# A change to a kernel

A Trainium2 kernel in Tile for eight cores. Each change is traced through the code before it is run; then its result is given, and at the end why.

## The inputs

From the reference program:

~~~python
kernel_name = 'mk_recurrent_d1_jaxref_r8_9c4b99'
~~~

The reference program's inputs, by name, type and shape, before any split over the cores:

~~~text
L0_attn_u: bfloat16 [2, 1024, 512]
L0_attn_Lambda_ri: bfloat16 [64, 2]
L0_attn_p_ri: bfloat16 [64, 2]
L0_attn_q_ri: bfloat16 [64, 2]
L0_attn_Vc_ri: bfloat16 [64, 64, 2]
L0_attn_Ct_ri: bfloat16 [1, 64, 2]
L0_attn_Bp: bfloat16 [64, 1]
L0_attn_D: bfloat16 [1]
L0_attn_log_step: bfloat16 [1]
L0_ffn_w1: bfloat16 [1376, 512]
L0_ffn_w3: bfloat16 [1376, 512]
L0_ffn_w2: bfloat16 [512, 1376]
L0_ffn_lora_A1: bfloat16 [16, 512]
L0_ffn_lora_B1: bfloat16 [1376, 16]
L0_ffn_lora_A3: bfloat16 [16, 512]
L0_ffn_lora_B3: bfloat16 [1376, 16]
L0_ffn_lora_A2: bfloat16 [16, 1376]
L0_ffn_lora_B2: bfloat16 [512, 16]
~~~

## The kernel

This version passes the check below.

~~~python
import math
import ml_dtypes
import numpy as np
import concourse.bass as bass
import concourse.tile as tile
from concourse import mybir
from concourse.libnrt import (
    PhysicalAddress,
    get_dma_mask_from_physical,
    logical_to_physical_core_id,
)
F32 = mybir.dt.float32
BF16 = mybir.dt.bfloat16
ALU = mybir.AluOpType
ACTF = mybir.ActivationFunctionType
AX = mybir.AxisListType
ENG = mybir.EngineType
DIM, HID, R, NST, L = 512, 1376, 16, 64, 512
U32 = mybir.dt.uint32
SEG = 172
NWARM = 9
GROUP = [list(range(8))]
def input_shard_spec():
    return {"L0_attn_u": ("core_a", ("core_b", "hbm"), None)}
def _tables():
    l = np.arange(L)
    al = np.pi * l / L
    c, sn = np.cos(al), np.sin(al)
    c[L // 2] = 0.0
    cs = np.stack([c, sn]).reshape(2, 2, L // 2).transpose(1, 0, 2)
    cs = np.repeat(cs.reshape(2, L), 64, axis=0).astype(np.float32)
    r = np.arange(128)[:, None, None]
    u = np.arange(4)[None, ::-1, None]
    k = np.arange(4)[None, None, :]
    w = np.exp(1j * np.pi * (128 * k + r) / L) * np.exp(1j * np.pi * k * u / 2)
    w = w * np.exp(2j * np.pi * r * u / L) / L
    wre = np.stack([w.real, -w.imag], axis=-1)
    wim = np.stack([w.imag, w.real], axis=-1)
    wz = np.concatenate([wre, wim], axis=1).reshape(128, 64)
    cr = np.cos(np.pi * (128 * np.arange(4)[None, :] + np.arange(128)[:, None]) / L)
    ph = 2 * np.pi * np.arange(128)[:, None] * np.arange(128)[None, ::-1] / 128
    two = np.zeros((128, 128))
    two[0:64] = np.tile(np.eye(64), (1, 2))
    tab = np.concatenate([cr, wz, two], axis=1).astype(np.float32)
    dft = np.concatenate([np.cos(ph), -np.sin(ph)], axis=1).astype(np.float32)
    return tuple(np.ascontiguousarray(a) for a in (tab, dft, cs))
def kernel(tc: tile.TileContext, ins: dict, outs: list) -> None:
    nc = tc.nc
    V, S, G, PE = nc.vector, nc.scalar, nc.gpsimd, nc.tensor
    x_d = ins["L0_attn_u"][0]
    out_d = outs[0].rearrange("b t d -> (b t) d")
    w1, w3, w2 = ins["L0_ffn_w1"], ins["L0_ffn_w3"], ins["L0_ffn_w2"]
    eye = np.eye(128)
    tab_n, dft_n, cs_n = _tables()
    tab_d = nc.inline_tensor(tab_n, name="tab_r")
    dft_d = nc.inline_tensor(dft_n, name="tab_dft")
    cs_d = nc.inline_tensor(cs_n, name="tab_cs")
    id_d = nc.inline_tensor(
        np.concatenate([eye, eye[::-1]], axis=1).astype(ml_dtypes.bfloat16), name="tab_id"
    )
    kpad = nc.dram_tensor("kpad", [1, 128 + L], BF16)
    with (
        tc.sbuf_pool(name="keep", bufs=1) as kp,
        tc.sbuf_pool(name="work", bufs=3) as wk,
        tc.psum_pool(name="ph", bufs=2) as ph,
        tc.psum_pool(name="po", bufs=1) as po,
        tc.psum_pool(name="pt", bufs=2) as pt,
    ):
        def dap(t, off, ap):
            v = t[tuple([slice(0, 1)] + [slice(None)] * (len(t.shape) - 1))]
            return bass.AP(tensor=v.tensor, offset=v.offset + off, ap=ap)
        x = kp.tile([128, 2, DIM], BF16, name="x")
        idj = kp.tile([128, 256], BF16, name="idj")
        ident = idj[:, 0:128]
        x1 = [kp.tile([128, 8, 256], BF16, name=f"x1_{t}") for t in range(2)]
        x1.append(kp.tile([128, 4, 256], BF16, name="x1_2"))
        x3 = [kp.tile([128, 8, 256], BF16, name=f"x3_{t}") for t in range(2)]
        x3.append(kp.tile([128, 4, 256], BF16, name="x3_2"))
        xr = kp.tile([128, 4, 256], BF16, name="xr")
        x2 = kp.tile([128, 17, 348], BF16, name="x2")
        aa = kp.tile([128, DIM], BF16, name="aa")
        bs = [kp.tile([32, 4, 2, 4, R], BF16, name=f"bs{i}") for i in range(2)]
        bl = [kp.tile([44, 8, R], BF16, name=f"bl{i}") for i in range(2)]
        bb = kp.tile([32, 5, 4, 2, 2, 32], BF16, name="bb")
        br = kp.tile([64, 8, 2, 2, 32], BF16, name="br")
        b2 = kp.tile([128, 4, R], BF16, name="b2")
        prm = kp.tile([NST, 4, 2], BF16, name="prm")
        vc = kp.tile([NST, NST, 2], BF16, name="vc")
        bp = kp.tile([NST, NST], BF16, name="bp")
        ls = kp.tile([NST, 1], BF16, name="ls")
        dsk = kp.tile([1, 1], BF16, name="dsk")
        tab = kp.tile([128, 196], F32, name="tab")
        dft = kp.tile([128, 256], F32, name="dft")
        cs = kp.tile([128, L], F32, name="cs")
        def ldw(eng, xt, w, t):
            for n in range(2):
                for a2 in range(2):
                    p = 64 * n + 32 * a2
                    if t < 2:
                        src = dap(w, (2 * t + n) * DIM + 256 * a2,
                                  [[4 * DIM, 32], [SEG * DIM, 8], [1, 256]])
                    else:
                        src = dap(w, (SEG * n + 128) * DIM + 256 * a2,
                                  [[DIM, 32], [2 * SEG * DIM, 4], [1, 256]])
                    eng.dma_start(out=xt[p : p + 32], in_=src)
        def late(i):
            G.dma_start(
                out=bl[i][:], in_=dap(ins[LB[i]], 128 * R, [[R, 44], [SEG * R, 8], [1, R]])
            )
        LB = ("L0_ffn_lora_B1", "L0_ffn_lora_B3")
        mh = kp.tile([128, 1], F32, name="mh")
        zer = kp.tile([128, 1], F32, name="zer")
        wz = kp.tile([128, 512], BF16, name="wz")
        zro = kp.tile([1, 128], BF16, name="zro")
        xn = kp.tile([128, 2, DIM], BF16, name="xn")
        xnT = [kp.tile([128, 4, 256], BF16, name=f"xnT{i}") for i in range(2)]
        xnS = kp.tile([128, 4, 256], BF16, name="xnS")
        low = kp.tile([128, 2, 256], BF16, name="low")
        lowt = kp.tile([128, 2, 256], F32, name="lowt")
        mk2 = kp.tile([128, 2], F32, name="mk2")
        aT = kp.tile([128, 4, 128], BF16, name="aT")
        bT = kp.tile([128, 6, 128], BF16, name="bT")
        gT = kp.tile([128, 6, 2, 256], BF16, name="gT")
        y1 = [kp.tile([128, 4, 4, 32, 2], BF16, name=f"y1_{t}") for t in range(5)]
        y3 = [kp.tile([128, 4, 4, 32, 2], BF16, name=f"y3_{t}") for t in range(5)]
        yr = kp.tile([128, 4, 4, 32, 2], BF16, name="yr")
        y2f = kp.tile([128, 2, 2, 17, 32, 2], BF16, name="y2f")
        y2b = kp.tile([128, 3, 17, 32], BF16, name="y2b")
        b2x = kp.tile([128, 4, 4, 32], BF16, name="b2x")
        b2T = kp.tile([128, DIM], BF16, name="b2T")
        s_sb = kp.tile([128, 2, L], BF16, name="s_sb")
        low2 = kp.tile([128, 256], BF16, name="low2")
        ops = [po.tile([128, DIM], F32, name=f"op{t}") for t in range(2)]
        order = tc.manual_schedule()
        order.__enter__()
        nc.sync.dma_start(out=x[:, 0, :], in_=x_d[0:128, :])
        S.dma_start(out=x[:, 1, :], in_=x_d[128:256, :])
        nc.sync.dma_start(out=idj[:], in_=id_d[:, :])
        V.memset(zer[:], 0.0)
        V.memset(wz[:], 0.0)
        V.memset(mh[:], -0.5)
        V.memset(mk2[:], 0.0)
        for i in range(2):
            for n in range(2):
                V.memset(mk2[64 * n + 32 * i : 64 * n + 32 * i + 32, i : i + 1], 2.0)
        V.memset(bb[:], 0.0)
        G.memset(aa[0:64], 0.0)
        SY = nc.sync
        ldw(SY, x1[0], w1, 0)
        ldw(SY, x3[0], w3, 0)
        for i, nm in enumerate(("L0_ffn_lora_A1", "L0_ffn_lora_A3")):
            SY.dma_start(out=aa[32 * i : 32 * i + R, :], in_=ins[nm][:, :])
        for i in range(2):
            SY.dma_start(
                out=bs[i][:].rearrange("j a n t r -> j (a n) (t r)"),
                in_=dap(ins[LB[i]], 0, [[4 * R, 32], [SEG * R, 8], [1, 4 * R]]),
            )
        ldw(SY, x1[1], w1, 1)
        ldw(SY, x3[1], w3, 1)
        SY.dma_start(out=tab[:], in_=tab_d[:, :])
        SY.dma_start(out=cs[:], in_=cs_d[:, :])
        def ldp(i, nm):
            G.dma_start(out=prm[:, i, :], in_=dap(ins["L0_attn_" + nm], 0, [[2, NST], [1, 2]]))
        ldp(0, "Lambda_ri")
        ldp(1, "p_ri")
        ldp(2, "Ct_ri")
        S.activation(out=zro[:], in_=wz[0:1, 0:128], func=ACTF.Silu)
        S.copy(out=xr[:].rearrange("p a d -> p (a d)")[:, 0:512], in_=wz[:])
        S.copy(out=xr[:].rearrange("p a d -> p (a d)")[:, 512:1024], in_=wz[:])
        S.copy(out=bT[:, 5], in_=wz[:, 0:128])
        S.copy(out=x2[:, 16, 0:348], in_=wz[:, 0:348])
        brf = br[:].rearrange("p a b c d -> p (a b c d)")
        for h in range(2):
            S.copy(out=brf[:, 512 * h : 512 * h + 512], in_=wz[0:64, :])
        S.copy(out=x2[:, 0:16, 344:348], in_=wz[:, 0:64].rearrange("p (a d) -> p a d", d=4))
        def ld2(a):
            SY.dma_start(
                out=x2[32 * a : 32 * a + 32, 0:16, 0:344],
                in_=w2[:, 344 * a : 344 * (a + 1)].rearrange("(b j) o -> j b o", j=32),
            )
        ld2(0)
        ldw(SY, x1[2], w1, 2)
        ld2(1)
        ldw(SY, x3[2], w3, 2)
        ld2(2)
        for a in range(4):
            SY.dma_start(
                out=x2[32 * a : 32 * a + R, 16, 0:344],
                in_=ins["L0_ffn_lora_A2"][:, 344 * a : 344 * (a + 1)],
            )
        ld2(3)
        SY.dma_start(out=dft[:], in_=dft_d[:, :])
        for i, w in enumerate((w1, w3)):
            for a2 in range(2):
                for n in range(2):
                    p = 64 * i + 32 * a2 + 16 * n
                    SY.dma_start(
                        out=xr[p : p + 12],
                        in_=dap(w, (SEG * n + 160) * DIM + 256 * a2,
                                [[DIM, 12], [2 * SEG * DIM, 4], [1, 256]]),
                    )
        def warm(k, n):
            for i in range(k):
                PE.matmul(ops[0][:, 0:n], lhsT=wz[:, 0:128], rhs=wz[:, 0:n], start=True, stop=True)
        warm(8, 512)
        mvs, rss, ves = [], [], []
        for t in range(2):
            mvs.append(wk.tile([128, 2], F32, name="mv"))
            rss.append(wk.tile([128, 1], F32, name="rs"))
            ves.append(wk.tile([128, 1], F32, name="ve"))
        def stats(t):
            st = wk.tile([128, 6], F32, name="st")
            V.bn_stats(out=st[:], in_=x[:, t, :])
            return st
        def rstd(t, st):
            V.bn_aggr(out=mvs[t][:], in_=st[:])
            V.tensor_scalar_add(out=ves[t][:], in0=mvs[t][:, 1:2], scalar1=1e-5)
            G.tensor_tensor(out=rss[t][:], in0=ves[t][:], in1=mh[:], op=ALU.pow)
        def norm(t):
            V.tensor_scalar(
                out=xn[:, t, :], in0=x[:, t, :], scalar1=mvs[t][:, 0:1], scalar2=rss[t][:],
                op0=ALU.subtract, op1=ALU.mult,
            )
        rstd(0, stats(0))
        G.dma_start(out=vc[:], in_=ins["L0_attn_Vc_ri"][:, :, :])
        st1 = stats(1)
        norm(0)
        rstd(1, st1)
        norm(1)
        def flip(y, xt):
            V.transpose(
                y[:].rearrange("p q a j e -> p q a (j e)").bitcast(U32),
                xt.bitcast(U32).rearrange("p a (i q) -> p q a i", q=4),
            )
        def fl(y, xs, u):
            flip(y[u], xs[u // 2][:, slice(u % 2, 8, 2) if u < 4 else slice(0, 4), :])
        G.dma_start(out=bp[:], in_=dap(ins["L0_attn_Bp"], 0, [[0, NST], [1, NST]]))
        ldp(3, "q_ri")
        G.dma_start(out=ls[:], in_=dap(ins["L0_attn_log_step"], 0, [[0, NST], [1, 1]]))
        G.dma_start(out=dsk[:], in_=dap(ins["L0_attn_D"], 0, [[1, 1], [1, 1]]))
        T2 = [slice(0, 128), slice(128, 256)]
        FT = slice(0, 256)
        tps = []
        for t in range(2):
            for h in range(2):
                pool, nm = (ph, "hp") if t and h else (pt, "tp")
                tp = pool.tile([128, 4, 128], BF16, name=nm)
                tps.append(tp)
                for k in range(4):
                    for n in range(2):
                        PE.transpose(
                            tp[64 * n : 64 * n + 64, k, :], xn[:, t, 4 * h + k : DIM : 8], ident
                        )
            for h in range(2):
                S.copy(out=xnT[h][:, :, T2[t]], in_=tps[2 * t + h][:])
        fl(y1, x1, 0)
        fl(y3, x3, 0)
        s4 = S4(nc, kp, pt, prm, vc, bp, ls, dsk, cs, tab, dft, kpad, idj[:, 128:256])
        s4.vb()
        S.copy(out=aa[64:128], in_=aa[0:64])
        fl(y1, x1, 1)
        fl(y3, x3, 1)
        s4.params()
        def mk_aT():
            ap = pt.tile([128, 4, 128], BF16, name="tp")
            for k in range(4):
                for n in range(2):
                    PE.transpose(ap[64 * n : 64 * n + 64, k, :], aa[:, 4 * n + k : DIM : 8], ident)
            S.copy(out=aT[:], in_=ap[:])
        def mk_bT():
            tp = pt.tile([128, 4, 128], BF16, name="tp")
            for g in range(4):
                for a in range(4):
                    PE.transpose(
                        tp[:, g, 32 * a : 32 * a + 32],
                        bb[:, g, a].rearrange("j n i r -> j (n i r)"), idj[0:32, 0:32],
                    )
            S.copy(out=bT[:, 0:4], in_=tp[:])
        def mk_bT2():
            tp = pt.tile([128, 128], BF16, name="tp")
            tr = pt.tile([128, 128], BF16, name="tp")
            for a in range(4):
                PE.transpose(
                    tp[:, 32 * a : 32 * a + 32],
                    bb[:, 4, a].rearrange("j n i r -> j (n i r)"), idj[0:32, 0:32],
                )
            for m in range(8):
                PE.transpose(
                    tr[:, 16 * m : 16 * m + 12],
                    br[32:44, m].rearrange("j n i r -> j (n i r)"), idj[32:44, 32:44],
                )
            S.copy(out=bT[:, 4], in_=tp[:])
            S.copy(
                out=bT[:, 5].rearrange("p (m j) -> p m j", j=16)[:, :, 0:12],
                in_=tr[:].rearrange("p (m j) -> p m j", j=16)[:, :, 0:12],
            )
        def mk_low():
            lps = [pt.tile([128, 256], F32, name="tp") for _ in range(2)]
            for k in range(4):
                for n in range(2):
                    q = slice(64 * n, 64 * n + 64)
                    PE.matmul(
                        lps[n][:], lhsT=aT[q, k, :], rhs=xnT[n][q, k, :], start=k == 0, stop=k == 3,
                        tile_position=(64 * n, 0),
                    )
            for i in range(2):
                S.mul(out=lowt[:, i], in_=lps[0][:], mul=mk2[:, i : i + 1])
            def fin():
                for i in range(2):
                    V.scalar_tensor_tensor(
                        out=low[:, i], in0=lps[1][:], scalar=mk2[:, i : i + 1], in1=lowt[:, i],
                        op0=ALU.mult, op1=ALU.add,
                    )
            return fin
        def main(hp, y, i, ts=FT, st=None):
            st = i == 0 if st is None else st
            for k in range(8):
                for n in range(2):
                    q = slice(64 * n, 64 * n + 64)
                    PE.matmul(
                        hp[:, n, i, ts], lhsT=y[q, k // 2, :, :, k % 2].rearrange("p a j -> p (a j)"),
                        rhs=xnT[k // 4][q, k % 4, ts], start=k == 0 and st, stop=False, tile_position=(64 * n, 0),
                        skip_group_check=True,
                    )
        def lora(hp, g, n, i, m, ts):
            p = slice(64 * n, 64 * n + 64)
            PE.matmul(
                hp[:, n, m, ts], lhsT=bT[p, 2 * (g % 2) + g // 2 if g < 4 else g, :], rhs=low[p, i, ts], start=False, stop=True,
                tile_position=(64 * n, 0), skip_group_check=True,
            )
        def acts(hp, u, ts, e):
            sg = wk.tile([128, 2, 256], BF16, name="sg")
            h3 = wk.tile([128, 2, 256], BF16, name="h3")
            if u < 5:
                S.activation(out=sg[:, :, ts], in_=hp[:, :, 0, ts], func=ACTF.Silu)
                S.copy(out=h3[:, :, ts], in_=hp[:, :, 1, ts])
                return lambda: e.tensor_tensor(
                    out=gT[:, u, :, ts], in0=h3[:, :, ts], in1=sg[:, :, ts], op=ALU.mult
                )
            S.activation(out=sg[:, 0, ts], in_=hp[:, 0, 0, ts], func=ACTF.Silu)
            return lambda: V.tensor_tensor(
                out=gT[:, 5, 0, ts], in0=hp[:, 1, 0, ts], in1=sg[:, 0, ts], op=ALU.mult
            )
        hps = {}
        def loras(u, ts=FT, e=V):
            hp = hps[u]
            if u < 5:
                for i in range(2):
                    for n in range(2):
                        lora(hp, u, n, i, i, ts)
            else:
                for n in range(2):
                    lora(hp, u, n, n, 0, ts)
            return acts(hp, u, ts, e)
        def new(u):
            hps[u] = ph.tile([128, 2, 2, 256], F32, name="hp")
        def xns(t):
            tp = pt.tile([128, 4, 128], BF16, name="tp")
            for k in range(4):
                PE.transpose(tp[:, k, :], xn[:, t, 128 * k : 128 * k + 128], ident)
            S.copy(out=xnS[:, :, t * 128 : (t + 1) * 128], in_=tp[:])
        xf = x2[:].bitcast(U32)
        def flip2(v, k):
            V.transpose(
                y2f[:, v, k].rearrange("p b j e -> p b (j e)").bitcast(U32),
                xf[:, :, 86 * v + k : 86 * v + k + 64 : 2],
            )
        new(0)
        main(hps[0], y1[0], 0, T2[0])
        main(hps[0], y3[0], 1, T2[0])
        main(hps[0], y1[0], 0, T2[1], False)
        main(hps[0], y3[0], 1, T2[1])
        mk_aT()
        for i in range(2):
            for n in range(2):
                S.copy(
                    out=bb[:, 0:4, :, n, i, 0:R],
                    in_=bs[i][:].rearrange("j a v (h n) r -> j n (v h) a r", n=2)[:, n],
                )
        mlow = mk_low()
        mk_bT()
        xf = x2[:].bitcast(U32)
        def flip2(v, k):
            V.transpose(
                y2f[:, v, k].rearrange("p b j e -> p b (j e)").bitcast(U32),
                xf[:, :, 86 * v + k : 86 * v + k + 64 : 2],
            )
        new(1)
        main(hps[1], y1[1], 0)
        s4.replicate()
        main(hps[1], y3[1], 1)
        fl(y1, x1, 2)
        fl(y1, x1, 3)
        fl(y3, x3, 2)
        fl(y3, x3, 3)
        mlow()
        s4.grid_a()
        m0 = loras(0)
        s4.square()
        m1 = loras(1, e=G)
        fl(y1, x1, 4)
        m0()
        s4.grid_b()
        fl(y3, x3, 4)
        s4.grid_c()
        G.dma_start(out=kpad[0:1, L : L + 128], in_=zro[:])
        for i in range(2):
            late(i)
        G.dma_start(out=b2[:], in_=ins["L0_ffn_lora_B2"].rearrange("(p k) r -> p k r", k=4))
        G.memset(b2x[:], 0.0)
        m1()
        for i in range(2):
            G.tensor_copy(
                out=bb[:, 4, :, :, i, 0:R], in_=bl[i][0:32].rearrange("j (a n) r -> j a n r", n=2)
            )
            G.tensor_copy(out=br[32:44, :, i, i, 0:R], in_=bl[i][32:44])
        G.tensor_scalar(
            out=b2x[:, :, :, 0:R], in0=b2[:].unsqueeze(2).broadcast_to([128, 4, 4, R]),
            scalar1=2.0, scalar2=None, op0=ALU.mult,
        )
        new(2)
        main(hps[2], y1[2], 0)
        xns(0)
        main(hps[2], y3[2], 1)
        m2 = loras(2, e=G)
        m2()
        new(3)
        main(hps[3], y1[3], 0)
        s4.kernel_a()
        main(hps[3], y3[3], 1)
        m3 = loras(3, e=G)
        xns(1)
        mk_bT2()
        new(4)
        main(hps[4], y1[4], 0)
        main(hps[4], y3[4], 1)
        m4 = loras(4)
        m3()
        flip2(0, 0)
        flip2(1, 0)
        s4.chain()
        flip2(0, 1)
        m4()
        flip2(1, 1)
        flip(yr, xr[:])
        new(5)
        s4.kernel_b()
        main(hps[5], yr, 0)
        m5 = loras(5)
        for n in range(2):
            V.transpose(y2b[:, n], x2[:, :, SEG * n + 128 : SEG * n + 160])
        rem = x2[:, :, 160:176]
        aps = [list(d) for d in rem.ap]
        m5()
        V.transpose(
            y2b[:, 2].rearrange("p b (n s) -> p b n s", n=2),
            bass.AP(tensor=rem.tensor, offset=rem.offset, ap=aps[:2] + [[SEG, 2]] + aps[2:]),
        )
        tp = pt.tile([128, 4, 128], BF16, name="tp")
        for k in range(4):
            PE.transpose(tp[:, k, :], b2x[:, k].rearrange("p c r -> p (c r)"), ident)
        S.copy(out=b2T[:].rearrange("p (f k) -> p k f", k=4), in_=tp[:])
        def w2c(g, n):
            if g < 4:
                return y2f[:, g % 2, g // 2, :, :, n]
            return y2b[:, n if g == 4 else 2]
        chunks = [(g, n) for g in range(5) for n in range(2)] + [(5, 0)]
        pieces = [(0, 0, 512), (1, 0, 256), (1, 256, 384), (1, 384, 512)]
        fin = [kp.tile([128, c1 - c0], BF16, name=f"fin{i}") for i, (t, c0, c1) in enumerate(pieces)]
        def conv(t):
            spt = pt.tile([128, L], F32, name="tp")
            for m in range(4):
                PE.matmul(
                    spt[:, 128 * m :], lhsT=xnS[:, m, T2[t]],
                    rhs=s4.hrev[:, L - 1 : 128 * m - 1 if m else None : -1],
                    start=m == 0, stop=m == 3, skip_group_check=True,
                )
            S.copy(out=s_sb[:, t, :], in_=spt[:])
        def down_low(t):
            l2 = pt.tile([128, 128], F32, name="tp")
            for i, (g, n) in enumerate(chunks):
                q = 32 * (i % 4)
                PE.matmul(
                    l2[q : q + 32, :], lhsT=w2c(g, n)[:, 16, :], rhs=gT[:, g, n, T2[t]],
                    start=i < 4, stop=i > 6, tile_position=(0, q),
                )
            V.tensor_copy(out=low2[:, T2[t]], in_=l2[:])
        def down(pc):
            t, c0, c1 = pieces[pc]
            op = ops[t][:, c0:c1]
            for i, (g, n) in enumerate(chunks):
                PE.matmul(
                    op, lhsT=gT[:, g, n, T2[t]], rhs=w2c(g, n)[:, c0 // 32 : c1 // 32, :],
                    start=i == 0, stop=False,
                )
            if c0 == 0 and t == 0:
                down_low(t)
                conv(t)
            PE.matmul(op, lhsT=low2[:, T2[t]], rhs=b2T[:, c0:c1], start=False, stop=True)
            sg2 = wk.tile([128, DIM], BF16, name="sg2")
            n = c1 - c0
            S.activation(out=sg2[:, 0:n], in_=op, func=ACTF.Silu)
            pr = wk.tile([128, DIM], BF16, name="pr")
            def tail():
                V.tensor_tensor(
                    out=pr[:, 0:n], in0=sg2[:, 0:n], in1=s_sb[:, t, c0:c1], op=ALU.mult
                )
                V.tensor_tensor(out=fin[pc][:], in0=pr[:, 0:n], in1=x[:, t, c0:c1], op=ALU.add)
            return tail
        down(0)()
        conv(1)
        down_low(1)
        for pc in range(1, len(pieces)):
            down(pc)()
        order.__exit__(None, None, None)
        res = [kp.tile([128, 8, c1 - c0], BF16, name=f"res{i}") for i, (t, c0, c1) in enumerate(pieces)]
        shared = [r[:] for r in res]
        with tc.collective(replica_groups=GROUP, shared_outs=shared, sems=len(pieces)) as cc:
            for arm in tc.SwitchCoreId([ENG.Pool, ENG.SP]):
                rank = arm.logical % 8
                base = arm.logical - rank
                phys = [
                    logical_to_physical_core_id(base + r, arm.node_id_4, trn_type="TRN2")
                    for r in range(8)
                ]
                masks = [get_dma_mask_from_physical(phys[r], phys[0]) for r in range(8)]
                if rank == 0:
                    cc.wait_entry_barrier(synchronizes=shared)
                    ov = out_d.rearrange("(r t p) d -> t p r d", t=2, p=128)
                    for i, (t, c0, c1) in enumerate(pieces):
                        nc.sync.dma_start(out=ov[t][:, 0, c0:c1], in_=fin[i][:])
                        n = sum(bin(masks[r]).count("1") for r in range(1, 8))
                        cc.wait_inc(cc.sems[i], n, acquire=[res[i][:]])
                        nc.sync.dma_start(out=ov[t][:, 1:8, c0:c1], in_=res[i][:, 1:8, :])
                else:
                    pa = PhysicalAddress.from_phys(phys[0], node_id=arm.node_id_4)
                    for i in range(len(pieces)):
                        cc.remote_dma(
                            res[i][:, rank, :], fin[i][:], remote_sem=cc.sems[i],
                            pid=pa.pnc, routing_id=pa.rid, dma_engine_mask=masks[rank],
                        )
class S4:
    def __init__(self, nc, kp, pt, prm, vc, bp, ls, dsk, cst, tab, dft, kpad, anti):
        self.__dict__.update(
            nc=nc, kp=kp, pt=pt, prm=prm, vc=vc, bp=bp, ls=ls, dsk=dsk, cst=cst, tab=tab,
            dft=dft, kpad=kpad, anti=anti,
        )
    def vb(self):
        nc, kp = self.nc, self.kp
        T = self.T = kp.tile([NST, 2, 2], F32, name="s4T")
        vb = kp.tile([NST, 2, NST], F32, name="vb")
        nc.gpsimd.tensor_tensor(
            out=vb[:], in0=self.vc[:].rearrange("p m c -> p c m"),
            in1=self.bp[:].unsqueeze(1).broadcast_to([NST, 2, NST]), op=ALU.mult,
        )
        self.red = lambda: nc.vector.reduce_sum(out=T[:, 0, :], in_=vb[:], axis=AX.X)
    def params(self):
        self.red()
        nc, kp = self.nc, self.kp
        V, G, S = nc.vector, nc.gpsimd, nc.scalar
        one = kp.tile([NST, 1], F32, name="c_e")
        G.memset(one[:], math.e)
        par = self.par = kp.tile([NST, 27], F32, name="par")
        nls = kp.tile([NST, 1], F32, name="nls")
        sig = par[:, 26:27]
        pf = kp.tile([NST, 4, 2], F32, name="pf")
        T = self.T
        Q = kp.tile([NST, 2, 2], F32, name="s4Q")
        G.tensor_copy(out=pf[:], in_=self.prm[:])
        G.tensor_copy(out=T[:, 1, :], in_=pf[:, 1, :])
        G.tensor_scalar(out=nls[:], in0=self.ls[:], scalar1=-1.0, scalar2=None, op0=ALU.mult)
        G.tensor_tensor(out=sig, in0=one[:], in1=nls[:], op=ALU.pow)
        G.tensor_scalar(out=sig, in0=sig, scalar1=2.0, scalar2=None, op0=ALU.mult)
        G.tensor_scalar(out=par[:, 24:25], in0=pf[:, 0, 0:1], scalar1=-1.0, scalar2=None, op0=ALU.mult)
        G.tensor_copy(out=par[:, 25:26], in_=pf[:, 0, 1:2])
        G.tensor_copy(out=Q[:, :, 0], in_=T[:, :, 1])
        G.tensor_scalar(out=Q[:, :, 1], in0=T[:, :, 0], scalar1=-1.0, scalar2=None, op0=ALU.mult)
        pv = par[:, 0:12].rearrange("p (j i c) -> p j i c", j=2, i=3)
        vf = pv[:, :, 0:2, :]
        ma = kp.tile([NST, 2, 2, 2], F32, name="ma")
        mb = kp.tile([NST, 2, 2, 2], F32, name="mb")
        for m, src, c in ((ma, T, 0), (mb, Q, 1)):
            G.tensor_tensor(
                out=m[:], in0=src[:].unsqueeze(1).broadcast_to([NST, 2, 2, 2]),
                in1=pf[:, 2:4, c : c + 1].unsqueeze(3).broadcast_to([NST, 2, 2, 2]), op=ALU.mult,
            )
        G.tensor_tensor(out=vf, in0=ma[:], in1=mb[:], op=ALU.add)
        def neg(o, i):
            G.tensor_scalar(out=o, in0=i, scalar1=-1.0, scalar2=None, op0=ALU.mult)
        neg(pv[:, 0, 2, 0:1], pv[:, 0, 1, 1:2])
        G.tensor_copy(out=pv[:, 0, 2, 1:2], in_=pv[:, 0, 1, 0:1])
        G.tensor_copy(out=pv[:, 1, 2, 0:1], in_=pv[:, 1, 0, 1:2])
        neg(pv[:, 1, 2, 1:2], pv[:, 1, 0, 0:1])
        vff = par[:, 0:12].rearrange("p (a c) -> p a c", c=2)
        vef = par[:, 12:24].rearrange("p (a c) -> p a c", c=2)
        G.tensor_copy(out=vef[:, :, 0], in_=vff[:, :, 1])
        neg(vef[:, :, 1], vff[:, :, 0])
        self.dz = kp.tile([1, 4], BF16, name="dz")
        G.memset(self.dz[:], 0.0)
        G.tensor_copy(out=self.dz[:, 3:4], in_=self.dsk[:])
    def replicate(self):
        nc, kp = self.nc, self.kp
        pps = self.pt.tile([128, 27], F32, name="tp")
        nc.tensor.matmul(
            pps[:], lhsT=self.tab[0:64, 68:196], rhs=self.par[:], start=True, stop=True
        )
        self.pr2 = kp.tile([128, 27], F32, name="pr2")
        nc.scalar.copy(out=self.pr2[:], in_=pps[:])
    def grid_a(self):
        nc, kp, pr2 = self.nc, self.kp, self.pr2
        V, G, S = nc.vector, nc.gpsimd, nc.scalar
        H = L // 2
        C, Sn = self.cst[:, 0:H], self.cst[:, H:L]
        fe = self.fe = kp.tile([128, 2, H], F32, name="fe")
        sq = kp.tile([128, 2, H], F32, name="sq")
        t1 = kp.tile([128, H], F32, name="t1")
        t2 = kp.tile([128, H], F32, name="t2")
        S.mul(out=t1[:], in_=C, mul=pr2[:, 25:26])
        S.mul(out=t2[:], in_=Sn, mul=pr2[:, 26:27])
        V.tensor_tensor(out=fe[:, 1], in0=t2[:], in1=t1[:], op=ALU.subtract)
        S.mul(out=fe[:, 0], in_=C, mul=pr2[:, 24:25])
        self.sq = sq
    def square(self):
        fe, sq, S = self.fe, self.sq, self.nc.scalar
        S.activation(out=sq[:], in_=fe[:], func=ACTF.Square)
    def grid_b(self):
        nc, kp, sq = self.nc, self.kp, self.sq
        d2 = self.d2 = kp.tile([128, L // 2], F32, name="d2")
        nc.vector.tensor_tensor(out=d2[:], in0=sq[:, 0], in1=sq[:, 1], op=ALU.add)
        nc.vector.reciprocal(out=d2[:], in_=d2[:])
    def grid_c(self):
        nc, kp = self.nc, self.kp
        H = L // 2
        ge = self.ge = kp.tile([128, 2, H], F32, name="ge")
        nc.vector.tensor_tensor(
            out=ge[:], in0=self.fe[:], in1=self.d2[:].unsqueeze(1).broadcast_to([128, 2, H]),
            op=ALU.mult,
        )
    def kernel_a(self):
        nc, kp, pt, tab = self.nc, self.kp, self.pt, self.tab
        V, G, PE, S = nc.vector, nc.gpsimd, nc.tensor, nc.scalar
        kk = self.kk = kp.tile([128, 4, 6, 2], F32, name="kk")
        for c in range(4):
            if c % 2 == 0:
                kkp = pt.tile([128, 2, 12], F32, name="tp")
            p = slice(64 * (c // 2), 64 * (c // 2) + 64)
            q = 128 * (c % 2)
            for j in range(2):
                PE.matmul(
                    kkp[:, c % 2, :], lhsT=self.ge[p, j, q : q + 128],
                    rhs=self.pr2[p, 12 * j : 12 * j + 12], start=j == 0, stop=j == 1,
                    tile_position=(64 * (c // 2), 0),
                )
            if c % 2:
                S.copy(out=kk[:, c - 1 : c + 1].rearrange("p a b c -> p a (b c)"), in_=kkp[:])
    def chain(self):
        nc, kp, tab, kk = self.nc, self.kp, self.tab, self.kk
        V = nc.vector
        cr = tab[:, 0:4]
        def tl(n, shape=(128, 4, 2)):
            return kp.tile(list(shape), F32, name=n)
        def bc(ap):
            return ap.unsqueeze(2).broadcast_to([128, 4, 2])
        den, dsq, rm = tl("den"), tl("dsq"), tl("rm", (128, 4))
        V.tensor_tensor(out=den[:], in0=kk[:, :, 4, :], in1=bc(cr), op=ALU.mult)
        m = tl("mm", (128, 4, 2, 2, 2))
        for i, k in enumerate((3, 5)):
            V.tensor_tensor(
                out=m[:, :, i], in0=kk[:, :, 1:3, :],
                in1=kk[:, :, k, :].unsqueeze(3).broadcast_to([128, 4, 2, 2]), op=ALU.mult,
            )
        V.tensor_scalar_add(out=den[:, :, 0], in0=den[:, :, 0], scalar1=1.0)
        p4 = tl("p4", (128, 4, 2, 2))
        V.tensor_tensor(out=p4[:], in0=m[:, :, :, 0, :], in1=m[:, :, :, 1, :], op=ALU.add)
        V.tensor_tensor(out=dsq[:], in0=den[:], in1=den[:], op=ALU.mult)
        nm = tl("nm", (128, 4, 2, 2))
        V.tensor_tensor(
            out=nm[:], in0=p4[:], in1=den[:].unsqueeze(3).broadcast_to([128, 4, 2, 2]), op=ALU.mult
        )
        V.tensor_tensor(out=rm[:], in0=dsq[:, :, 0], in1=dsq[:, :, 1], op=ALU.add)
        A = tl("at")
        V.tensor_tensor(out=A[:], in0=nm[:, :, 0], in1=nm[:, :, 1], op=ALU.add)
        V.reciprocal(out=rm[:], in_=rm[:])
        V.tensor_tensor(out=rm[:], in0=rm[:], in1=cr, op=ALU.mult)
        V.tensor_tensor(out=A[:], in0=A[:], in1=bc(rm[:]), op=ALU.mult)
        V.tensor_tensor(out=A[:], in0=kk[:, :, 0, :], in1=A[:], op=ALU.subtract)
        zp = tl("zp", (128, 8, 8))
        V.tensor_tensor(
            out=zp[:], in0=tab[:, 4:68].rearrange("p (a b) -> p a b", a=8),
            in1=A[:].rearrange("p a b -> p (a b)").unsqueeze(1).broadcast_to([128, 8, 8]),
            op=ALU.mult,
        )
        self.z = kp.tile([128, 8], F32, name="z")
        V.reduce_sum(out=self.z[:], in_=zp[:], axis=AX.X)
    def kernel_b(self):
        nc, kp, pt, tab = self.nc, self.kp, self.pt, self.tab
        V, PE, S = nc.vector, nc.tensor, nc.scalar
        z = self.z
        kps = pt.tile([128, 4], F32, name="tp")
        PE.matmul(kps[:], lhsT=self.dft[:, 0:128], rhs=z[:, 0:4], start=True, stop=False)
        PE.matmul(kps[:], lhsT=self.dft[:, 128:256], rhs=z[:, 4:8], start=False, stop=False)
        PE.matmul(kps[:], lhsT=self.anti[0:1, :], rhs=self.dz[:], start=False, stop=True)
        kbf = kp.tile([128, 4], BF16, name="kbf")
        S.copy(out=kbf[:], in_=kps[:])
        kpad = self.kpad
        nc.sync.dma_start(out=kpad[0, 0:L].rearrange("(p u) -> p u", u=4), in_=kbf[:])
        base = kpad[0:1, :]
        rd = bass.AP(tensor=base.tensor, offset=base.offset, ap=[[1, 128], [1, L]])
        self.hrev = kp.tile([128, L], BF16, name="hrev")
        nc.sync.dma_start(out=self.hrev[:], in_=rd)
~~~

## The check

Each version is built for the chip and then run in the instruction-level simulator with its race detector on. The run must end, and the outputs must be finite and agree with the reference within bounds. A version can fail by a data race, a semaphore race, a deadlock, NaN or inf, wrong values, a read of memory that it has not written, or a refusal by the build. The simulator fills memory that was never written with NaN and refuses most reads of bytes that still belong to an earlier tile. Tile gives a tile its slot at its first write; tiles of one tag take their slots in the order in which the code first writes them, while other ready work may be reordered; a deadlock over slots is found when the kernel is built.

## Change 1, to the kernel above

~~~diff
--- before.py
+++ after.py
@@ -115,11 +115,11 @@
         xn = kp.tile([128, 2, DIM], BF16, name="xn")
         xnT = [kp.tile([128, 4, 256], BF16, name=f"xnT{i}") for i in range(2)]
         xnS = kp.tile([128, 4, 256], BF16, name="xnS")
-        low = kp.tile([128, 2, 256], BF16, name="low")
-        lowt = kp.tile([128, 2, 256], F32, name="lowt")
+        low = kp.tile([128, 256], BF16, name="low")
+        lowt = kp.tile([128, 256], F32, name="lowt")
         mk2 = kp.tile([128, 2], F32, name="mk2")
         aT = kp.tile([128, 4, 128], BF16, name="aT")
-        bT = kp.tile([128, 6, 128], BF16, name="bT")
+        bT = kp.tile([128, 2, 6, 128], BF16, name="bT")
         gT = kp.tile([128, 6, 2, 256], BF16, name="gT")
         y1 = [kp.tile([128, 4, 4, 32, 2], BF16, name=f"y1_{t}") for t in range(5)]
         y3 = [kp.tile([128, 4, 4, 32, 2], BF16, name=f"y3_{t}") for t in range(5)]
@@ -130,7 +130,8 @@
         b2T = kp.tile([128, DIM], BF16, name="b2T")
         s_sb = kp.tile([128, 2, L], BF16, name="s_sb")
         low2 = kp.tile([128, 256], BF16, name="low2")
-        ops = [po.tile([128, DIM], F32, name=f"op{t}") for t in range(2)]
+        opp = po.tile([128, 2, 2, 256], F32, name="opp")
+        ops = [opp[:, t].rearrange("p a b -> p (a b)") for t in range(2)]
         order = tc.manual_schedule()
         order.__enter__()
         nc.sync.dma_start(out=x[:, 0, :], in_=x_d[0:128, :])
@@ -167,7 +168,7 @@
         S.activation(out=zro[:], in_=wz[0:1, 0:128], func=ACTF.Silu)
         S.copy(out=xr[:].rearrange("p a d -> p (a d)")[:, 0:512], in_=wz[:])
         S.copy(out=xr[:].rearrange("p a d -> p (a d)")[:, 512:1024], in_=wz[:])
-        S.copy(out=bT[:, 5], in_=wz[:, 0:128])
+        S.copy(out=bT[:, :, 5], in_=wz[:, 0:256].rearrange("p (i c) -> p i c", i=2))
         S.copy(out=x2[:, 16, 0:348], in_=wz[:, 0:348])
         brf = br[:].rearrange("p a b c d -> p (a b c d)")
         for h in range(2):
@@ -261,6 +262,12 @@
         fl(y1, x1, 1)
         fl(y3, x3, 1)
         s4.params()
+        for i in range(2):
+            for n in range(2):
+                V.tensor_copy(
+                    out=bb[:, 0:4, :, n, i, 0:R],
+                    in_=bs[i][:].rearrange("j a v (h n) r -> j n (v h) a r", n=2)[:, n],
+                )
         def mk_aT():
             ap = pt.tile([128, 4, 128], BF16, name="tp")
             for k in range(4):
@@ -275,7 +282,8 @@
                         tp[:, g, 32 * a : 32 * a + 32],
                         bb[:, g, a].rearrange("j n i r -> j (n i r)"), idj[0:32, 0:32],
                     )
-            S.copy(out=bT[:, 0:4], in_=tp[:])
+            for i in range(2):
+                S.mul(out=bT[:, i, 0:4], in_=tp[:], mul=mk2[:, i : i + 1])
         def mk_bT2():
             tp = pt.tile([128, 128], BF16, name="tp")
             tr = pt.tile([128, 128], BF16, name="tp")
@@ -289,11 +297,13 @@
                     tr[:, 16 * m : 16 * m + 12],
                     br[32:44, m].rearrange("j n i r -> j (n i r)"), idj[32:44, 32:44],
                 )
-            S.copy(out=bT[:, 4], in_=tp[:])
-            S.copy(
-                out=bT[:, 5].rearrange("p (m j) -> p m j", j=16)[:, :, 0:12],
-                in_=tr[:].rearrange("p (m j) -> p m j", j=16)[:, :, 0:12],
-            )
+            for i in range(2):
+                S.mul(out=bT[:, i, 4], in_=tp[:], mul=mk2[:, i : i + 1])
+                S.mul(
+                    out=bT[:, i, 5].rearrange("p (m j) -> p m j", j=16)[:, :, 0:12],
+                    in_=tr[:].rearrange("p (m j) -> p m j", j=16)[:, :, 0:12],
+                    mul=mk2[:, i : i + 1],
+                )
         def mk_low():
             lps = [pt.tile([128, 256], F32, name="tp") for _ in range(2)]
             for k in range(4):
@@ -303,15 +313,8 @@
                         lps[n][:], lhsT=aT[q, k, :], rhs=xnT[n][q, k, :], start=k == 0, stop=k == 3,
                         tile_position=(64 * n, 0),
                     )
-            for i in range(2):
-                S.mul(out=lowt[:, i], in_=lps[0][:], mul=mk2[:, i : i + 1])
-            def fin():
-                for i in range(2):
-                    V.scalar_tensor_tensor(
-                        out=low[:, i], in0=lps[1][:], scalar=mk2[:, i : i + 1], in1=lowt[:, i],
-                        op0=ALU.mult, op1=ALU.add,
-                    )
-            return fin
+            S.copy(out=lowt[:], in_=lps[0][:])
+            return lambda: V.tensor_tensor(out=low[:], in0=lps[1][:], in1=lowt[:], op=ALU.add)
         def main(hp, y, i, ts=FT, st=None):
             st = i == 0 if st is None else st
             for k in range(8):
@@ -325,7 +328,7 @@
         def lora(hp, g, n, i, m, ts):
             p = slice(64 * n, 64 * n + 64)
             PE.matmul(
-                hp[:, n, m, ts], lhsT=bT[p, 2 * (g % 2) + g // 2 if g < 4 else g, :], rhs=low[p, i, ts], start=False, stop=True,
+                hp[:, n, m, ts], lhsT=bT[p, i, 2 * (g % 2) + g // 2 if g < 4 else g, :], rhs=low[p, ts], start=False, stop=True,
                 tile_position=(64 * n, 0), skip_group_check=True,
             )
         def acts(hp, u, ts, e):
@@ -353,12 +356,29 @@
                     lora(hp, u, n, n, 0, ts)
             return acts(hp, u, ts, e)
         def new(u):
-            hps[u] = ph.tile([128, 2, 2, 256], F32, name="hp")
+            hps[u] = opp if u == 2 else ph.tile([128, 2, 2, 256], F32, name="hp")
         def xns(t):
             tp = pt.tile([128, 4, 128], BF16, name="tp")
             for k in range(4):
                 PE.transpose(tp[:, k, :], xn[:, t, 128 * k : 128 * k + 128], ident)
             S.copy(out=xnS[:, :, t * 128 : (t + 1) * 128], in_=tp[:])
+        xf = x2[:].bitcast(U32)
+        def flip2(v, k):
+            V.transpose(
+                y2f[:, v, k].rearrange("p b j e -> p b (j e)").bitcast(U32),
+                xf[:, :, 86 * v + k : 86 * v + k + 64 : 2],
+            )
+        new(0)
+        main(hps[0], y1[0], 0, T2[0])
+        main(hps[0], y3[0], 1, T2[0])
+        main(hps[0], y1[0], 0, T2[1], False)
+        main(hps[0], y3[0], 1, T2[1])
+        mk_aT()
+        mk_bT()
+        new(1)
+        main(hps[1], y1[1], 0)
+        mlow = mk_low()
+        main(hps[1], y3[1], 1)
         xf = x2[:].bitcast(U32)
         def flip2(v, k):
             V.transpose(
@@ -385,19 +405,17 @@
                 y2f[:, v, k].rearrange("p b j e -> p b (j e)").bitcast(U32),
                 xf[:, :, 86 * v + k : 86 * v + k + 64 : 2],
             )
-        new(1)
-        main(hps[1], y1[1], 0)
         s4.replicate()
-        main(hps[1], y3[1], 1)
-        fl(y1, x1, 2)
-        fl(y1, x1, 3)
-        fl(y3, x3, 2)
-        fl(y3, x3, 3)
-        mlow()
         s4.grid_a()
         m0 = loras(0)
         s4.square()
         m1 = loras(1, e=G)
+        fl(y1, x1, 2)
+        fl(y1, x1, 3)
+        fl(y3, x3, 2)
+        mlow()
+        fl(y3, x3, 3)
+        s4.grid_f()
         fl(y1, x1, 4)
         m0()
         s4.grid_b()
@@ -616,8 +634,8 @@
         t1 = kp.tile([128, H], F32, name="t1")
         t2 = kp.tile([128, H], F32, name="t2")
         S.mul(out=t1[:], in_=C, mul=pr2[:, 25:26])
-        S.mul(out=t2[:], in_=Sn, mul=pr2[:, 26:27])
-        V.tensor_tensor(out=fe[:, 1], in0=t2[:], in1=t1[:], op=ALU.subtract)
+        G.tensor_scalar(out=t2[:], in0=Sn, scalar1=pr2[:, 26:27], scalar2=None, op0=ALU.mult)
+        self.grid_f = lambda: V.tensor_tensor(out=fe[:, 1], in0=t2[:], in1=t1[:], op=ALU.subtract)
         S.mul(out=fe[:, 0], in_=C, mul=pr2[:, 24:25])
         self.sq = sq
     def square(self):
~~~

### Trace

1. Hunks in diff order.
 - `low` and `lowt` lose the axis of two; `bT` gains one and becomes `[128, 2, 6, 128]`.
 - `ops` become views of one PSUM tile `opp`, `[128, 2, 2, 256]` F32.
 - The clear of `bT[:, 5]` becomes `bT[:, :, 5]`.
 - Four `V.tensor_copy` into `bb[:, 0:4]` appear after `s4.params()`.
 - `mk_bT` and `mk_bT2` write `bT[:, i]` through `S.mul` by `mk2`.
 - `mk_low` copies `lps[0]` to `lowt` and returns one closure that adds `lps[1]` into `low`.
 - `lora` reads `bT[p, i, ...]` and `low[p, ts]`.
 - `new(2)` uses `opp`.
 - A block from `new(0)` to `main(hps[1], y3[1], 1)` is added, and the old block from `new(0)` to `mk_bT()` stays behind it.
 - The old `new(1)` and its mains go. `mlow()` and the flips of group 2 and 3 move below `m1 = loras(1, e=G)`.
 - `s4.grid_f()` is a new call after `fl(y3, x3, 3)`.
 - In `grid_a`, `t2` moves to G, and the write of `fe[:, 1]` moves into the lambda `grid_f`.

2. Shapes and space. `low` shrinks by 512 bytes per partition and `lowt` by 1024; `bT` grows by 1536. The net is zero. PSUM: `ph` holds 2 tiles of 4 KiB, four banks. `opp` holds 4 KiB, two banks. `pt` holds two slots of one bank. The total is eight banks, as before. `opp[:, t]` flattened is 512 fp32, exactly one bank, so `ops[t][:, c0:c1]` stays in one bank.

3. `bT` masking. `mk2[:, i]` is 2.0 on partitions 64n+32i to 64n+32i+31 and zero elsewhere. Formerly the mask and the factor sat on `low`; now they sit on the stationary operand with the same partition index. The contraction over `p` gives the same product. `bT[:, i, 5]` columns 12 to 15 of each 16 come from the clear: `wz[:, 0:256]` seen as `[128, 2, 128]` matches `bT[:, :, 5]`. The scale is a per-partition `[128,1]` operand, which ScalarE takes. This place closes.

4. The `bb` copies on V. `bb[:, 0:4, :, n, i, 0:R]` has `V.memset(bb[:], 0.0)` before it, and `bs[i]` arrives by a DMA issued earlier. The same bytes are written again by the surviving `S.copy` loop, with the same values. That repetition is wasteful but changes no number.

5. The repeated block. Does the second `new(0)` starve a slot? `ph` tag `hp`: the transpose tile `tps[3]` is first, then the first `hps[0]`, then `hps[1]`, then the second `hps[0]`. The first `hps[0]` has only matmul accessors and is never read, so it is finished once its matmuls are. `tps[3]` ends with the copy to `xnT[1]`. The second `hps[0]` therefore takes the slot of the first, while `hps[1]` stays live. It starts with `start=True` for k = 0, i = 0, T2[0], which clears the bits of each bank, so no stale sum is kept. No cycle shows here.

6. The `pt` slots. Order: `ap`, `tp` of `mk_bT`, `lps[0]`, `lps[1]`, then `ap`, `lps[0]`, `lps[1]`, `tp` of `mk_bT`, and `pps` of `replicate`. The first closure returned by `mk_low` is bound to `mlow` and then overwritten by `mlow = mk_low()` in the surviving block, so it is never called; the first `lps[1]` ends with its matmuls. The second `lps[1]` stays live until `mlow()` runs. `tp` of `mk_bT` and then `pps` can reuse the other slot, freed by `S.copy(out=lowt[:], ...)` and then by the two `S.mul`. No tile that must precede `mlow()` needs both slots. This is not a deadlock on what is printed.

7. Who writes `low` before it is read? Its only writer is the lambda `V.tensor_tensor(out=low[:], in0=lps[1][:], in1=lowt[:], op=ALU.add)`. A search for calls of `mlow()` finds one, in the changed order:
 `s4.replicate()`, `s4.grid_a()`, `m0 = loras(0)`, `s4.square()`, `m1 = loras(1, e=G)`, `fl(y1, x1, 2)`, `fl(y1, x1, 3)`, `fl(y3, x3, 2)`, `mlow()`.
 `loras(0)` does not defer its matmuls. It runs `lora(hp, u, n, i, i, ts)` at once, four times, each with `rhs=low[p, ts]`; only the multiply into `gT` sits in the returned lambda. With u = 0, i = 0, n = 0 the first read is `low[0:64, 0:256]`. At that point the code has traced no write to `low`: no memset, no DMA, no earlier call of a closure. `loras(1, e=G)` then reads it four more times.
 Could Tile order the write ahead of the read? Dependencies come from the access history in the order of the code, so a read traced before the first write has no producer; the later write is ordered behind the read. In the passing code `mlow()` stood above `m0 = loras(0)`, and that order has been inverted.
 Finding: the PE reads `low`, memory that nothing has written, on every schedule.

8. `fe` and `square`. `grid_a` now writes only `fe[:, 0]`, by `S.mul(out=fe[:, 0], ...)`. `fe[:, 1]` is written by `self.grid_f`, called after `m1` and after `mlow()`. `s4.square()` stands between `m0` and `m1` and runs `S.activation(out=sq[:], in_=fe[:], func=ACTF.Square)` over both halves. So `fe[:, 1]`, 256 fp32 on 128 partitions, is also read before its first write. This is a second fault of the same kind. `grid_b` later forms `d2` from `sq[:, 1]`.

9. `t2` on G. `G.tensor_scalar` reads `Sn` and the pointer `pr2[:, 26:27]`, both SBUF, and writes SBUF, so the ban on PSUM for GpSimd that the Trainium skill's PSUM page states is not met. `pr2` is written by `nc.scalar.copy` in `replicate`, before. It closes.

10. `new(2)` on `opp`. The warm matmuls are its earlier accesses; `down(0)` writes it only after `acts` of group 2 has read it in code order. `main` with i = 0, k = 0 uses `start=True` in each bank n. It closes as well.

11. Weighing. Two reads precede their only writers: `low` by the first `lora` of group 0, and `fe[:, 1]` by `square`. Neither depends on timing. `low` comes first in the code, and it has no write at all before the read, so either Tile finds no slot for it or the simulator finds unwritten bytes. If the simulator let the fill through, NaN would enter `hps[0]`, which is the less direct name for the same fault. The forecast is a failure by a read of memory never written.

Verdict before the run: it reads memory that it has not written, or goes out of bounds (chance of passing: 2 in 100).

### Result

The version read memory that it had not written, or went out of bounds.

~~~text
concourse.bass_interp.WorkerFailure: Worker process crashed during simulation: 1 (exit code 1), 2 (exit code 1), 3 (exit code 1), 4 (exit code 1), 5 (exit code 1), 6 (exit code 1), 7 (exit code 1), 8 (exit code 1)
Worker 1 raised RuntimeError: Attempt to read data for sbuf tensor low_143 (id: 40) accessed memory that's uninitialized
(The other workers' errors are in this exception's `raised`, and on stderr.)
~~~

## Trying a fix

Step 7 found this fault: the message's sbuf tensor `low_143` is `low`, read by `m0 = loras(0)` ahead of `mlow()`. Step 8's `fe[:, 1]`, read by `s4.square()` ahead of `s4.grid_f()`, is the same slip. Both readers, and `m1`, must follow both writers.

~~~diff
--- before.py
+++ after.py
@@ -408,7 +408,4 @@
         s4.replicate()
         s4.grid_a()
-        m0 = loras(0)
-        s4.square()
-        m1 = loras(1, e=G)
         fl(y1, x1, 2)
         fl(y1, x1, 3)
@@ -417,4 +414,7 @@
         fl(y3, x3, 3)
         s4.grid_f()
+        m0 = loras(0)
+        s4.square()
+        m1 = loras(1, e=G)
         fl(y1, x1, 4)
         m0()
~~~

`low` and `fe[:, 1]` now have traced writers before their readers, and `m0()`, `s4.grid_b()` and `m1()` still follow. No tile or byte is added. Between the old and new places nothing asks for a `tp` or `hp` slot. The repeated block stays: its second `hps[0]` starts afresh and its `bb` and `bT` values repeat. The remaining risk is a fault in code that the first run did not reach, such as `opp` serving group 2. Chance of passing: 88 in 100.

The patched version passed the check.

The run confirms the order of the two writers and the slots of the printed version; the patched version was not run on a chip. It cures both faults and keeps `mlow()` where change 1 put it. "Both readers, and `m1`, must follow both writers" is too strong: `loras` reads only `low` of the two, `s4.square()` only `fe`. No run tested that need alone. The repeated block from `new(0)`, whose first `mlow` closure is never called, remains to be removed.

## Why change 1 failed

The rule that decides the case is the check's: bytes that were never written may as a rule not be read by a plain matmul such as those of `lora`. Tile builds dependencies in traced order, so it cannot supply a producer whose call stands later. Before the change, `mlow()` stood above `m0 = loras(0)`, and `grid_a` wrote `fe[:, 1]` itself, above `s4.square()`; those two places protected the reads.

By the code a chip would be harmed too: groups 0 and 1 would add LoRA terms formed from whatever bytes lay in `low` (not run).

The trace in hindsight. The forecast was right, and step 7 decided it. The result settles the open alternative in step 11, "either Tile finds no slot for it": the program was built and the simulator refused the read. The second fault, in step 8, is real by the code, but the message does not reach it; in the patched version `s4.grid_f()` stands before `s4.square()`, so that version does not have it. The pass also agrees with steps 5 and 6, which found no starved slot in the repeated block.

To carry over. When a change moves calls of deferred closures such as `mlow()` or `grid_f()`, find the first writer of the bytes that each reader takes, and check that this write is traced above the reader. For a write or a read inside a closure, the place that counts is where the closure is called.
